# A change to a kernel

A Trainium2 kernel in raw Bass. Each change is traced through the code before it is run; then its result is given, and at the end why.

## The inputs

From the reference program:

~~~python
kernel_name = 'mk_dlrm_tower_d1_rec_r8_1dcc26'
~~~

The reference program's inputs, by name, type and shape:

~~~text
dense_ctx: float32 [512, 16]
ids: int32 [512, 32]
tbl_0: float32 [12500, 256]
tbl_1: float32 [1250, 256]
tbl_2: float32 [12500, 256]
tbl_3: float32 [1000, 256]
tbl_4: float32 [12500, 256]
tbl_5: float32 [1250, 256]
tbl_6: float32 [1250, 256]
tbl_7: float32 [1250, 256]
tbl_8: float32 [1250, 256]
tbl_9: float32 [12500, 256]
tbl_10: float32 [12500, 256]
tbl_11: float32 [1250, 256]
tbl_12: float32 [1000, 256]
tbl_13: float32 [1000, 256]
tbl_14: float32 [1250, 256]
tbl_15: float32 [1250, 256]
tbl_16: float32 [12500, 256]
tbl_17: float32 [12500, 256]
tbl_18: float32 [1250, 256]
tbl_19: float32 [1000, 256]
tbl_20: float32 [12500, 256]
tbl_21: float32 [1250, 256]
tbl_22: float32 [1250, 256]
tbl_23: float32 [1250, 256]
tbl_24: float32 [1000, 256]
tbl_25: float32 [1250, 256]
tbl_26: float32 [1250, 256]
tbl_27: float32 [1250, 256]
tbl_28: float32 [1000, 256]
tbl_29: float32 [1000, 256]
tbl_30: float32 [1000, 256]
tbl_31: float32 [1250, 256]
W_top1: float32 [512, 512]
b_top1: float32 [512]
W_top2: float32 [512, 256]
b_top2: float32 [256]
W_top3: float32 [256, 1]
~~~

## The kernel

This version passes the check below.

~~~python
from contextlib import ExitStack
import concourse.bass as bass
import numpy as np
from concourse import mybir
F32 = mybir.dt.float32
I32 = mybir.dt.int32
ALU = mybir.AluOpType
ACT = mybir.ActivationFunctionType
P = 128
B = 512
F = 32
D = 256
KD = D // P
CTX = 16
H1, H2 = 512, 256
KH1, KH2 = H1 // P, H2 // P
J = P // F
TILES = B // J
PAIRS = TILES // 2
UNIT = 8
UNITS = TILES // UNIT
RING = 8
XT_RING = 8
S = F // 2
Q = 4
MM = S // Q
N = 128
WARM = 14
FIRST = 4
BATCHES = [(0, 32), (32, 32), (64, 32), (96, 32)]
LAST = len(BATCHES) - 1
TURN = [(first + tiles) // 2 + 2 for first, tiles in BATCHES]
LAST_UNIT = UNITS - 1
LAST_PAIR = PAIRS - 1
CELLS = [(j, q) for j in range(J) for q in range(Q)]
DVE_CELLS, ACT_CELLS = CELLS[:9], CELLS[9:]
LAST_CELLS = [CELLS[:7], CELLS[7:13], CELLS[13:]]
LANE = np.arange(F)[:, None]
SLOT = np.arange(S)[None, :]
TAKES_UPPER = np.where(LANE < S, LANE >= SLOT, LANE - S < SLOT)
def ended_unit(p):
    return 2 * p // UNIT if (2 * p + 2) % UNIT == 0 else None
def samples(batch):
    first, tiles = BATCHES[batch]
    return slice(first * J, (first + tiles) * J)
def count(batch):
    return BATCHES[batch][1] * J
def dlrm_tower(nc, table, ids, eye, takes_upper, ctx_t, w1z, w1c, b1, w2, b2, w3, y):
    with ExitStack() as stack:
        def sbuf(name, shape, dt=F32):
            return stack.enter_context(nc.sbuf_tensor(name, shape, dt))
        def psum(name, shape):
            return stack.enter_context(nc.psum_tensor(name, shape, F32))
        def sem(name):
            return stack.enter_context(nc.semaphore(name))
        ids_sb = sbuf("ids_sb", [P, B // J + 1], I32)
        row_number = sbuf("row_number", [P, B // J], I32)
        rows = sbuf("rows", [P, RING, D])
        identity = sbuf("identity", [P, P])
        b1_sb = sbuf("b1_sb", [P, KH1])
        b2_sb = sbuf("b2_sb", [P, KH2])
        w3_sb = sbuf("w3_sb", [P, KH2])
        upper_sb = sbuf("upper_sb", [P, UNIT, S], I32)
        xt = sbuf("xt", [P, XT_RING, 2, KD, P])
        slots = sbuf("slots", [P, 2, UNIT, F])
        z = sbuf("z", [P, MM, B])
        ctx_sb = sbuf("ctx_sb", [CTX, B])
        w1c_sb = sbuf("w1c_sb", [CTX, H1])
        w1z_sb = sbuf("w1z_sb", [P, MM, H1])
        w2_sb = sbuf("w2_sb", [P, KH1, H2])
        h1_sb = sbuf("h1_sb", [P, KH1, N])
        h2_sb = sbuf("h2_sb", [P, KH2, N])
        y_sb = sbuf("y_sb", [1, B])
        xt_ps = [psum(f"xt_ps{i}", [P, 2, KD, P]) for i in range(2)]
        gram_ps = [psum(f"gram_ps{i}", [P, UNIT, J, F]) for i in range(2)]
        mlp_ps = [psum(f"mlp_ps{i}", [P, 4, N]) for i in range(2)]
        ids_loaded = sem("ids_loaded")
        identity_loaded = sem("identity_loaded")
        upper_loaded = sem("upper_loaded")
        ctx_loaded = sem("ctx_loaded")
        w1_loaded = sem("w1_loaded")
        b1_loaded = sem("b1_loaded")
        b2_loaded = sem("b2_loaded")
        w3_loaded = sem("w3_loaded")
        w2_loaded = sem("w2_loaded")
        numbered = sem("numbered")
        rows_landed = [sem(f"rows_landed{i}") for i in range(RING)]
        transposed = sem("pairs_transposed")
        xt_ready = [sem("xt_even_ready"), sem("xt_odd_ready")]
        last_xt_ready = [sem("xt_126_ready"), sem("xt_127_ready")]
        gram_ready = sem("gram_pairs_ready")
        blocks_ready = sem("blocks_ready")
        last_blocks_ready = sem("last_blocks_ready")
        slots_ready = sem("slots_ready")
        z_dve = sem("z_dve")
        z_act = sem("z_act")
        z_pool = sem("z_pool")
        h1_done = sem("h1_done")
        h1_ready = sem("h1_ready")
        h2_done = sem("h2_done")
        h2_ready = sem("h2_ready")
        y_done = sem("y_done")
        y_ready = sem("y_ready")
        y_stored = sem("y_stored")
        def h1_ps(batch, n):
            if batch == LAST and n < 2:
                return xt_ps[n][:, 0, 0, 0:count(batch)]
            if batch == LAST:
                return gram_ps[0][:, UNIT // 2 * (n - 2)].rearrange("p j f -> p (j f)")[:, 0:count(batch)]
            return mlp_ps[n % 2][:, n // 2, 0:count(batch)]
        def tile_ps(n):
            return xt_ps[0][:, 0] if n == TILES - 1 else xt_ps[n // 2 % 2][:, n % 2]
        def product_ps(n):
            if n >= 2 * LAST_PAIR:
                return mlp_ps[0][:, n % 2, :]
            return gram_ps[n // UNIT % 2][:, n % UNIT].rearrange("p j f -> p (j f)")
        def h2_ps(batch, n):
            return mlp_ps[n][:, 2, 0:count(batch)]
        def y_ps(batch):
            return mlp_ps[0][0:1, 3, 0:count(batch)]
        block = stack.enter_context(nc.Block())
        @block.sync
        def _(sp):
            sp.dma_start(ids_sb[:], ids).then_inc(ids_loaded, 16)
            sp.dma_start(identity[:], eye).then_inc(identity_loaded, 16)
            sp.wait_ge(transposed, 1)
            sp.dma_start(upper_sb[:], takes_upper).then_inc(upper_loaded, 16)
            sp.dma_start(ctx_sb[:], ctx_t).then_inc(ctx_loaded, 16)
            sp.dma_start(w1c_sb[:], w1c).then_inc(ctx_loaded, 16)
            sp.dma_start(w1z_sb[:], w1z).then_inc(w1_loaded, 16)
            sp.dma_start(b1_sb[:], b1).then_inc(b1_loaded, 16)
            sp.dma_start(w2_sb[:], w2.rearrange("(k p) n -> p k n", p=P)).then_inc(w2_loaded, 16)
            sp.dma_start(b2_sb[:], b2).then_inc(b2_loaded, 16)
            sp.dma_start(w3_sb[:], w3).then_inc(w3_loaded, 16)
            sp.wait_ge(y_ready, LAST + 1)
            sp.dma_start(y.rearrange("b o -> o b"), y_sb[:]).then_inc(y_stored, 16)
            sp.wait_ge(y_stored, 16)
        def spread(engine, copy, cells, done, u):
            engine.wait_ge(slots_ready, u + 1 if u < LAST_UNIT else u + 2)
            to = z[:].rearrange("p m (g j) -> p m g j", j=J)
            for j, q in cells:
                held = slots[F * j:F * j + F, u % 2, :, 0:S].rearrange("p g (m q) -> p m g q", q=Q)
                last = copy(to[F * q:F * q + F, :, UNIT * u:UNIT * (u + 1), j], held[:, :, :, q])
            last.then_inc(done, 1)
        @block.gpsimd
        def _(pool):
            for n in range(TILES):
                if n in (0, FIRST):
                    pool.wait_ge(numbered, 1 if n == 0 else 2)
                if n >= RING and n % 2 == 0:
                    pool.wait_ge(transposed, (n - RING) // 2 + 1)
                nc.gpsimd.indirect_dma_start(
                    rows[:, n % RING, :], None, table,
                    bass.IndirectOffsetOnAxis(ap=row_number[:, n:n + 1], axis=0),
                ).then_inc(rows_landed[n % RING], 16)
            spread(pool, nc.gpsimd.tensor_copy, LAST_CELLS[2], z_pool, LAST_UNIT)
        def copy_pair(engine, copy, p):
            if p >= XT_RING:
                engine.wait_ge(gram_ready, p - XT_RING + 1)
            engine.wait_ge(transposed, p + 1)
            copy(xt[:, p % XT_RING], xt_ps[p % 2][:]).then_inc(xt_ready[p % 2], 1)
        def copy_last(engine, copy, i):
            engine.wait_ge(gram_ready, LAST_PAIR - XT_RING + 1)
            engine.wait_ge(transposed, LAST_PAIR + 1 + i)
            copy(xt[:, LAST_PAIR % XT_RING, i], tile_ps(2 * LAST_PAIR + i)).then_inc(last_xt_ready[i], 1)
        def take_blocks(engine, copy, quadrants, u, tiles, pairs, done):
            engine.wait_ge(gram_ready, pairs)
            if u >= 2:
                engine.wait_ge(z_dve, u - 1)
                engine.wait_ge(z_act, u - 1)
            for j in quadrants:
                held = gram_ps[u % 2][F * j:F * j + F, tiles, j, :]
                if pairs == PAIRS:
                    held = mlp_ps[0][F * j:F * j + F, 0:2, :].rearrange("p g (j f) -> p g j f", j=J)[:, :, j, :]
                last = copy(slots[F * j:F * j + F, u % 2, tiles, :], held)
            last.then_inc(done, 1)
        ALL, FIRST_SIX, LAST_TWO = slice(0, UNIT), slice(0, UNIT - 2), slice(UNIT - 2, UNIT)
        @block.vector
        def _(dve):
            def take_upper(u, tiles, taken, times):
                dve.wait_ge(upper_loaded, 16)
                dve.wait_ge(taken, times)
                nc.vector.copy_predicated(slots[:, u % 2, tiles, 0:S], upper_sb[:, tiles, :],
                                          slots[:, u % 2, tiles, S:F]).then_inc(slots_ready, 1)
            def relu2(batch, n):
                dve.wait_ge(b2_loaded, 16)
                dve.wait_ge(h2_done, batch * KH2 + (n + 1))
                nc.vector.tensor_scalar(h2_sb[:, n, 0:count(batch)], h2_ps(batch, n), b2_sb[:, n:n + 1], 0.0,
                                        ALU.add, ALU.max).then_inc(h2_ready, 1)
            def keep_y(batch):
                dve.wait_ge(y_done, batch + 1)
                nc.vector.tensor_copy(y_sb[0:1, samples(batch)], y_ps(batch)).then_inc(y_ready, 1)
            def unit(u):
                take_blocks(dve, nc.vector.tensor_copy, (0, 1), u, ALL, UNIT // 2 * (u + 1), blocks_ready)
                take_upper(u, ALL, blocks_ready, 2 * (u + 1))
                spread(dve, nc.vector.tensor_copy, DVE_CELLS, z_dve, u)
            dve.wait_ge(ids_loaded, 16)
            for tiles in (slice(0, FIRST), slice(FIRST, TILES)):
                some = ids_sb[:, tiles]
                nc.vector.tensor_tensor(row_number[:, tiles], some, ids_sb[:, TILES:TILES + 1].broadcast_to(some.shape),
                                        ALU.add).then_inc(numbered, 1)
            for p in range(LAST_PAIR):
                if p % 2 == 0:
                    copy_pair(dve, nc.vector.tensor_copy, p)
                if p and ended_unit(p - 1) is not None:
                    unit(ended_unit(p - 1))
                for batch in range(LAST):
                    if p == TURN[batch] + KH1:
                        for n in range(KH2):
                            relu2(batch, n)
                    if p == TURN[batch] + KH1 + 1:
                        keep_y(batch)
            copy_last(dve, nc.vector.tensor_copy, 0)
            take_blocks(dve, nc.vector.tensor_copy, (0, 1), LAST_UNIT, FIRST_SIX, LAST_PAIR, blocks_ready)
            take_upper(LAST_UNIT, FIRST_SIX, blocks_ready, 2 * UNITS)
            take_blocks(dve, nc.vector.tensor_copy, (0, 1), LAST_UNIT, LAST_TWO, PAIRS, last_blocks_ready)
            take_upper(LAST_UNIT, LAST_TWO, last_blocks_ready, 2)
            spread(dve, nc.vector.tensor_copy, LAST_CELLS[0], z_dve, LAST_UNIT)
            for n in range(KH2):
                relu2(LAST, n)
            keep_y(LAST)
        @block.scalar
        def _(act):
            def relu1(batch, n):
                act.wait_ge(b1_loaded, 16)
                act.wait_ge(h1_done, batch * KH1 + (n + 1))
                nc.scalar.activation(h1_sb[:, n, 0:count(batch)], h1_ps(batch, n), ACT.Relu,
                                     bias=b1_sb[:, n:n + 1]).then_inc(h1_ready, 1)
            def unit(u):
                take_blocks(act, nc.scalar.copy, (2, 3), u, ALL, UNIT // 2 * (u + 1), blocks_ready)
                spread(act, nc.scalar.copy, ACT_CELLS, z_act, u)
            for p in range(LAST_PAIR):
                if p and ended_unit(p - 1) is not None:
                    unit(ended_unit(p - 1))
                if p % 2 == 1:
                    copy_pair(act, nc.scalar.copy, p)
                for batch in range(LAST):
                    if TURN[batch] <= p < TURN[batch] + KH1:
                        relu1(batch, p - TURN[batch])
            take_blocks(act, nc.scalar.copy, (2, 3), LAST_UNIT, FIRST_SIX, LAST_PAIR, blocks_ready)
            copy_last(act, nc.scalar.copy, 1)
            take_blocks(act, nc.scalar.copy, (2, 3), LAST_UNIT, LAST_TWO, PAIRS, last_blocks_ready)
            spread(act, nc.scalar.copy, LAST_CELLS[1], z_act, LAST_UNIT)
            for n in range(KH1):
                relu1(LAST, n)
        @block.tensor
        def _(pe):
            def transpose(n):
                pe.wait_ge(rows_landed[n % RING], 16 * (n // RING + 1))
                for k in range(KD):
                    done = nc.tensor.transpose(tile_ps(n)[:, k, :], rows[:, n % RING, k * P:(k + 1) * P], identity[:])
                return done
            def transposes(p):
                if p >= 2:
                    pe.wait_ge(xt_ready[p % 2], p // 2)
                transpose(2 * p)
                transpose(2 * p + 1).then_inc(transposed, 1)
            def last_transposes():
                pe.wait_ge(xt_ready[1], LAST_PAIR // 2)
                transpose(TILES - 2).then_inc(transposed, 1)
                pe.wait_ge(xt_ready[0], LAST_PAIR // 2 + 1)
                transpose(TILES - 1).then_inc(transposed, 1)
            def product(n):
                for k in range(KD):
                    x = xt[:, n // 2 % XT_RING, n % 2, k, :]
                    done = nc.tensor.matmul(product_ps(n), x, x, start=(k == 0), stop=(k == KD - 1))
                return done
            def gram(p):
                u = 2 * p // UNIT
                pe.wait_ge(xt_ready[p % 2], p // 2 + 1)
                if 2 * p % UNIT == 0 and u >= 2:
                    pe.wait_ge(blocks_ready, 2 * (u - 1))
                product(2 * p)
                product(2 * p + 1).then_inc(gram_ready, 1)
            def last_gram():
                pe.wait_ge(y_ready, LAST)
                pe.wait_ge(last_xt_ready[0], 1)
                product(TILES - 2)
                pe.wait_ge(last_xt_ready[1], 1)
                product(TILES - 1).then_inc(gram_ready, 1)
            def context(batch, n):
                pe.wait_ge(ctx_loaded, 32)
                if batch and n == 0:
                    pe.wait_ge(y_ready, batch)
                nc.tensor.matmul(h1_ps(batch, n), w1c_sb[:, n * P:(n + 1) * P], ctx_sb[:, samples(batch)],
                                 start=True, stop=False)
            def z_complete(batch):
                first, tiles = BATCHES[batch]
                pe.wait_ge(w1_loaded, 16)
                pe.wait_ge(z_dve, (first + tiles) // UNIT)
                pe.wait_ge(z_act, (first + tiles) // UNIT)
                if batch == LAST:
                    pe.wait_ge(z_pool, 1)
            def layer1(batch, n):
                for m in range(MM):
                    done = nc.tensor.matmul(h1_ps(batch, n), w1z_sb[:, m, n * P:(n + 1) * P], z[:, m, samples(batch)],
                                            start=False, stop=(m == MM - 1))
                done.then_inc(h1_done, 1)
            def layer2(batch, n, chunks):
                pe.wait_ge(w2_loaded, 16)
                for k in chunks:
                    pe.wait_ge(h1_ready, batch * KH1 + (k + 1))
                    last = nc.tensor.matmul(h2_ps(batch, n), w2_sb[:, k, n * P:(n + 1) * P],
                                            h1_sb[:, k, 0:count(batch)], start=(k == 0), stop=(k == KH1 - 1))
                    if k == KH1 - 1:
                        last.then_inc(h2_done, 1)
            def layer3(batch):
                pe.wait_ge(w3_loaded, 16)
                for k in range(KH2):
                    pe.wait_ge(h2_ready, batch * KH2 + (k + 1))
                    last = nc.tensor.matmul(y_ps(batch), w3_sb[:, k:k + 1], h2_sb[:, k, 0:count(batch)], start=(k == 0),
                                            stop=(k == KH2 - 1))
                last.then_inc(y_done, 1)
            pe.wait_ge(identity_loaded, 16)
            for p in range(LAST_PAIR):
                transposes(p)
                if p:
                    gram(p - 1)
                for batch in range(LAST):
                    n = p - TURN[batch]
                    if 0 <= n < KH1:
                        if n == 0:
                            z_complete(batch)
                        if n >= 2:
                            pe.wait_ge(h1_ready, batch * KH1 + (n - 1))
                        context(batch, n)
                        layer1(batch, n)
                    if n == KH1:
                        pe.wait_ge(h1_ready, batch * KH1 + KH1)
                        for i in range(KH2):
                            layer2(batch, i, range(KH1))
                    if n == KH1 + 1:
                        layer3(batch)
            gram(LAST_PAIR - 1)
            last_transposes()
            last_gram()
            pe.wait_ge(last_xt_ready[0], 1)
            pe.wait_ge(last_xt_ready[1], 1)
            pe.wait_ge(blocks_ready, 2 * LAST_UNIT)
            for n in range(KH1):
                context(LAST, n)
            for _ in range(WARM):
                nc.tensor.transpose(mlp_ps[1][:, 3, :], identity[:], identity[:])
            z_complete(LAST)
            layer1(LAST, 0)
            for k in range(KH1):
                if k + 1 < KH1:
                    layer1(LAST, k + 1)
                for n in range(KH2):
                    layer2(LAST, n, [k])
            layer3(LAST)
def kernel(**inputs):
    import concourse.bacc as bacc
    from concourse.bass_utils import run_bass_kernel_spmd
    tables = [np.asarray(inputs[f"tbl_{f}"]) for f in range(F)]
    first_row = np.concatenate([[0], np.cumsum([t.shape[0] for t in tables])[:-1]]).astype(np.int32)
    w1 = np.asarray(inputs["W_top1"])
    pair_row = np.zeros((F, F), np.int64)
    pair_row[np.triu_indices(F, k=1)] = np.arange(F * (F - 1) // 2)
    w1z = np.zeros((P, MM, H1), w1.dtype)
    for lane in range(F):
        for slot in range(S):
            other = slot + S * int(TAKES_UPPER[lane, slot])
            if lane != other and not (lane >= S and other == lane - S):
                w1z[F * (slot % Q) + lane, slot // Q] = w1[pair_row[min(lane, other), max(lane, other)]]
    arrays = {
        "table": np.concatenate(tables),
        "ids": np.concatenate([np.asarray(inputs["ids"]).reshape(B // J, P).T, np.tile(first_row, J)[:, None]], axis=1),
        "eye": np.eye(P, dtype=np.float32),
        "takes_upper": np.repeat(np.tile(TAKES_UPPER.astype(np.int32), (J, 1))[:, None, :], UNIT, axis=1),
        "ctx_t": np.ascontiguousarray(np.asarray(inputs["dense_ctx"]).T),
        "w1z": w1z,
        "w1c": np.ascontiguousarray(w1[F * (F - 1) // 2:]),
        "b1": np.ascontiguousarray(np.asarray(inputs["b_top1"]).reshape(KH1, P).T),
        "w2": np.asarray(inputs["W_top2"]),
        "b2": np.ascontiguousarray(np.asarray(inputs["b_top2"]).reshape(KH2, P).T),
        "w3": np.ascontiguousarray(np.asarray(inputs["W_top3"]).reshape(KH2, P).T),
    }
    nc = bacc.Bacc("TRN2", target_bir_lowering=False, num_devices=1)
    drams = [nc.dram_tensor(f"in_{name}", a.shape, mybir.dt.from_np(a.dtype), kind="ExternalInput").ap()
             for name, a in arrays.items()]
    y = nc.dram_tensor("out_y", (B, 1), F32, kind="ExternalOutput").ap()
    dlrm_tower(nc, *drams, y)
    result = run_bass_kernel_spmd(nc, [{f"in_{name}": a for name, a in arrays.items()}], core_ids=[0])
    return result.results[0]["out_y"]
~~~

## The check

Each version is built for the chip and then run in the instruction-level simulator with its race detector on. The run must end, and the outputs must be finite and agree with the reference within bounds. A version can fail by a data race, a semaphore race, a deadlock, NaN or inf, wrong values, a read of memory that it has not written, or a refusal by the build. The simulator fills memory that was never written with NaN and refuses most reads of bytes that still belong to an earlier tile.

## Change 1, to the kernel above

~~~diff
--- before.py
+++ after.py
@@ -33,7 +33,6 @@
 LAST_UNIT = UNITS - 1
 LAST_PAIR = PAIRS - 1
 CELLS = [(j, q) for j in range(J) for q in range(Q)]
-DVE_CELLS, ACT_CELLS = CELLS[:9], CELLS[9:]
 LAST_CELLS = [CELLS[:7], CELLS[7:13], CELLS[13:]]
 LANE = np.arange(F)[:, None]
 SLOT = np.arange(S)[None, :]
@@ -86,7 +85,7 @@
         numbered = sem("numbered")
         rows_landed = [sem(f"rows_landed{i}") for i in range(RING)]
         transposed = sem("pairs_transposed")
-        xt_ready = [sem("xt_even_ready"), sem("xt_odd_ready")]
+        xt_ready = sem("xt_pairs_ready")
         last_xt_ready = [sem("xt_126_ready"), sem("xt_127_ready")]
         gram_ready = sem("gram_pairs_ready")
         blocks_ready = sem("blocks_ready")
@@ -158,16 +157,13 @@
             if p >= XT_RING:
                 engine.wait_ge(gram_ready, p - XT_RING + 1)
             engine.wait_ge(transposed, p + 1)
-            copy(xt[:, p % XT_RING], xt_ps[p % 2][:]).then_inc(xt_ready[p % 2], 1)
+            copy(xt[:, p % XT_RING], xt_ps[p % 2][:]).then_inc(xt_ready, 1)
         def copy_last(engine, copy, i):
             engine.wait_ge(gram_ready, LAST_PAIR - XT_RING + 1)
             engine.wait_ge(transposed, LAST_PAIR + 1 + i)
             copy(xt[:, LAST_PAIR % XT_RING, i], tile_ps(2 * LAST_PAIR + i)).then_inc(last_xt_ready[i], 1)
         def take_blocks(engine, copy, quadrants, u, tiles, pairs, done):
             engine.wait_ge(gram_ready, pairs)
-            if u >= 2:
-                engine.wait_ge(z_dve, u - 1)
-                engine.wait_ge(z_act, u - 1)
             for j in quadrants:
                 held = gram_ps[u % 2][F * j:F * j + F, tiles, j, :]
                 if pairs == PAIRS:
@@ -191,17 +187,15 @@
                 dve.wait_ge(y_done, batch + 1)
                 nc.vector.tensor_copy(y_sb[0:1, samples(batch)], y_ps(batch)).then_inc(y_ready, 1)
             def unit(u):
-                take_blocks(dve, nc.vector.tensor_copy, (0, 1), u, ALL, UNIT // 2 * (u + 1), blocks_ready)
-                take_upper(u, ALL, blocks_ready, 2 * (u + 1))
-                spread(dve, nc.vector.tensor_copy, DVE_CELLS, z_dve, u)
+                take_blocks(dve, nc.vector.tensor_copy, range(J), u, ALL, UNIT // 2 * (u + 1), blocks_ready)
+                take_upper(u, ALL, blocks_ready, u + 1)
+                spread(dve, nc.vector.tensor_copy, CELLS, z_dve, u)
             dve.wait_ge(ids_loaded, 16)
             for tiles in (slice(0, FIRST), slice(FIRST, TILES)):
                 some = ids_sb[:, tiles]
                 nc.vector.tensor_tensor(row_number[:, tiles], some, ids_sb[:, TILES:TILES + 1].broadcast_to(some.shape),
                                         ALU.add).then_inc(numbered, 1)
             for p in range(LAST_PAIR):
-                if p % 2 == 0:
-                    copy_pair(dve, nc.vector.tensor_copy, p)
                 if p and ended_unit(p - 1) is not None:
                     unit(ended_unit(p - 1))
                 for batch in range(LAST):
@@ -212,7 +206,7 @@
                         keep_y(batch)
             copy_last(dve, nc.vector.tensor_copy, 0)
             take_blocks(dve, nc.vector.tensor_copy, (0, 1), LAST_UNIT, FIRST_SIX, LAST_PAIR, blocks_ready)
-            take_upper(LAST_UNIT, FIRST_SIX, blocks_ready, 2 * UNITS)
+            take_upper(LAST_UNIT, FIRST_SIX, blocks_ready, LAST_UNIT + 2)
             take_blocks(dve, nc.vector.tensor_copy, (0, 1), LAST_UNIT, LAST_TWO, PAIRS, last_blocks_ready)
             take_upper(LAST_UNIT, LAST_TWO, last_blocks_ready, 2)
             spread(dve, nc.vector.tensor_copy, LAST_CELLS[0], z_dve, LAST_UNIT)
@@ -226,17 +220,12 @@
                 act.wait_ge(h1_done, batch * KH1 + (n + 1))
                 nc.scalar.activation(h1_sb[:, n, 0:count(batch)], h1_ps(batch, n), ACT.Relu,
                                      bias=b1_sb[:, n:n + 1]).then_inc(h1_ready, 1)
-            def unit(u):
-                take_blocks(act, nc.scalar.copy, (2, 3), u, ALL, UNIT // 2 * (u + 1), blocks_ready)
-                spread(act, nc.scalar.copy, ACT_CELLS, z_act, u)
             for p in range(LAST_PAIR):
-                if p and ended_unit(p - 1) is not None:
-                    unit(ended_unit(p - 1))
-                if p % 2 == 1:
-                    copy_pair(act, nc.scalar.copy, p)
+                copy_pair(act, nc.scalar.copy, p)
                 for batch in range(LAST):
                     if TURN[batch] <= p < TURN[batch] + KH1:
                         relu1(batch, p - TURN[batch])
+            act.wait_ge(z_dve, LAST_UNIT - 1)
             take_blocks(act, nc.scalar.copy, (2, 3), LAST_UNIT, FIRST_SIX, LAST_PAIR, blocks_ready)
             copy_last(act, nc.scalar.copy, 1)
             take_blocks(act, nc.scalar.copy, (2, 3), LAST_UNIT, LAST_TWO, PAIRS, last_blocks_ready)
@@ -252,13 +241,12 @@
                 return done
             def transposes(p):
                 if p >= 2:
-                    pe.wait_ge(xt_ready[p % 2], p // 2)
+                    pe.wait_ge(xt_ready, p - 1)
                 transpose(2 * p)
                 transpose(2 * p + 1).then_inc(transposed, 1)
             def last_transposes():
-                pe.wait_ge(xt_ready[1], LAST_PAIR // 2)
+                pe.wait_ge(xt_ready, LAST_PAIR)
                 transpose(TILES - 2).then_inc(transposed, 1)
-                pe.wait_ge(xt_ready[0], LAST_PAIR // 2 + 1)
                 transpose(TILES - 1).then_inc(transposed, 1)
             def product(n):
                 for k in range(KD):
@@ -267,9 +255,9 @@
                 return done
             def gram(p):
                 u = 2 * p // UNIT
-                pe.wait_ge(xt_ready[p % 2], p // 2 + 1)
+                pe.wait_ge(xt_ready, p + 1)
                 if 2 * p % UNIT == 0 and u >= 2:
-                    pe.wait_ge(blocks_ready, 2 * (u - 1))
+                    pe.wait_ge(blocks_ready, u - 1)
                 product(2 * p)
                 product(2 * p + 1).then_inc(gram_ready, 1)
             def last_gram():
@@ -288,8 +276,8 @@
                 first, tiles = BATCHES[batch]
                 pe.wait_ge(w1_loaded, 16)
                 pe.wait_ge(z_dve, (first + tiles) // UNIT)
-                pe.wait_ge(z_act, (first + tiles) // UNIT)
                 if batch == LAST:
+                    pe.wait_ge(z_act, 1)
                     pe.wait_ge(z_pool, 1)
             def layer1(batch, n):
                 for m in range(MM):
@@ -336,7 +324,7 @@
             last_gram()
             pe.wait_ge(last_xt_ready[0], 1)
             pe.wait_ge(last_xt_ready[1], 1)
-            pe.wait_ge(blocks_ready, 2 * LAST_UNIT)
+            pe.wait_ge(blocks_ready, LAST_UNIT)
             for n in range(KH1):
                 context(LAST, n)
             for _ in range(WARM):
~~~

### Trace

1. The diff, hunk by hunk.
 - `DVE_CELLS, ACT_CELLS` goes.
 - The `xt_ready` pair becomes one semaphore, `xt_pairs_ready`.
 - `copy_pair` increments that one. `take_blocks` loses its waits on `z_dve` and `z_act` (buffer `slots`).
 - DVE `unit` takes `range(J)` quadrants, waits `blocks_ready >= u + 1`, and spreads all 16 `CELLS`. DVE loses `copy_pair`.
 - DVE tail: `take_upper(..., blocks_ready, LAST_UNIT + 2)`.
 - ACT loses `unit`, copies every pair, and gains `act.wait_ge(z_dve, LAST_UNIT - 1)`.
 - PE waits change: `transposes` to `p - 1`, `last_transposes` to `LAST_PAIR`, `gram` to `p + 1` and `blocks_ready, u - 1`.
 - `z_complete` waits `z_act` only for the last batch. The tail waits `blocks_ready, LAST_UNIT`.

2. Constants: TILES 128, PAIRS 64, UNITS 16, LAST_UNIT 15, LAST_PAIR 63, `XT_RING` 8. Does any use of the dropped names remain? `DVE_CELLS` and `ACT_CELLS` were used only in the two `unit` functions, both altered. `xt_ready[...]` is gone from `copy_pair`, `transposes`, `last_transposes` and `gram`. No stale name.

3. `xt_ready` counts. ACT alone increments, for p = 0..62, total 63. `transposes(2)` overwrites `xt_ps[0]` and waits 1, pair 0 copied. `transposes(30)` waits 29, pair 28 copied. `transposes(62)` waits 61, pair 60 copied. `gram(0)` waits 1 and `gram(62)` waits 63. `last_transposes` waits 63, so pairs 61 (`xt_ps[1]`) and 62 (`xt_ps[0]`) are both out before tiles 126 and 127 go in. Only one engine increments, so each value names one copy.

4. xt ring. `copy_pair` for p = 8 waits `gram_ready >= 1`; for p = 62 it waits 55, pair 54 consumed. DVE's `copy_last` waits 56, pair 55, which held slot 7. Closed.

5. Does losing the `z_dve` wait in `take_blocks` let DVE overwrite `slots[u % 2]` early? Unit u's copies follow `spread` of unit u-2 on the same queue, and in between `spread(u-1)` waited `slots_ready >= u`, raised by `take_upper(u-1)`, issued after `spread(u-2)`. The Trainium skill's PSUM page gives VectorE a strict FIFO queue. The overwrite is behind the read. Before unit 15, ACT writes quadrants 2 and 3 of `slots[:, 1]`; `z_dve >= 14` means units 0..13 have spread, unit 13 being the last holder of parity 1. Closed for ACT as well.

6. `slots_ready`: 15 from units 0..14, then two in the tail, total 17; `spread` for unit 15 waits `u + 2` = 17. `z_act` gets a single increment from ACT's tail `spread`, and `z_complete(LAST)` waits 1. For batch 0, `z_dve >= 4` covers all cells of units 0..3, since DVE now does all 16. For the last batch, 16 is reached by the tail spread. These counts agree.

7. `blocks_ready` counts. Units 0..14 on DVE give one each. The tail then gives one from DVE and one from ACT, total 17. Tail wait `LAST_UNIT + 2` = 17 needs all. PE `gram` for unit 2 waits 1 (unit 0 taken); for unit 15 waits 14 (unit 13 taken).

8. Two engines now feed `blocks_ready` near the end. Can ACT's tail increment arrive before DVE's for unit 14? DVE's wait there is `take_upper(14, ALL, blocks_ready, 15)`. ACT's tail requires `z_dve >= 14` (unit 13 spread) and `gram_ready >= 63`. `gram(62)` needs `xt_ready >= 63`, all ACT copies; its unit gate at pair 60 is `blocks_ready >= 14`, satisfied by units 0..13. The pair copies need `transposed` and `gram_ready` only.

9. Other chains from DVE's unit 14 to ACT or PE: DVE calls `unit(14)` at p = 60. Batch 2 has TURN 50, with `relu2` at p = 54 and `keep_y` at 55, all earlier on DVE. `z_complete(2)` wants `z_dve >= 12`. PE's `last_transposes` needs only `xt_ready`. Nothing after unit 13 on DVE gates pairs 60..62 or ACT's tail.

10. Thus, after 14, the value 15 can come from ACT's `last.then_inc(done, 1)` for quadrants 2 and 3 of unit 15, or from DVE's copy for unit 14. If ACT's comes first, DVE's wait for 15 is satisfied while its own four copies may be in flight, and `copy_predicated` reads `slots[:, 0]` they write. The Vector page of the Trainium skill warns that queue order on VectorE does not make a same-engine read-after-write safe without a semaphore.

11. Was this closed in the earlier code? There unit 14 waited for 30; ACT's units 14 and 15 over a base of 28 would also reach 30. But ACT's tail needed `gram_ready` 63, hence `xt_ready[0]` from DVE's `copy_pair(62)`, which sat after `unit(14)` and its wait in DVE's stream. Moving the even copies to ACT removes that ordering, and the new `act.wait_ge(z_dve, LAST_UNIT - 1)` stops one unit short of restoring it.

12. PE's tail wait `blocks_ready >= 15` has the same two possible sources. It protects `gram_ps[0]`, which unit 14 reads and `h1_ps(LAST, 2)` and `h1_ps(LAST, 3)` write. The preceding `last_xt_ready[0]` comes from DVE's `copy_last`, queued after unit 14, so the data there are ordered, though the count is ambiguous.

13. Deadlock: ACT finishes all pair copies before its new `z_dve` wait. `relu1` at p = 18 needs `z_dve` 4, from DVE at p = 16, which needs `gram_ready` 16, available before PE's pair 18. DVE's `relu2` at p = 22 needs PE's `layer2` at p = 22, whose `gram(21)` needs only `blocks_ready` 4 at unit 5's first pair, from unit 3 at DVE's p = 16. No cycle.

14. Operand legality: `range(J)` copies start at partitions 0, 32, 64 and 96 for both source and destination, and every spread cell is an SBUF copy of the earlier kind on DVE.

15. Forecast: indices, rings and totals hold, but the wait for 15 on `blocks_ready` can be met by two unordered increments, one from ACT's unit 15 and one from DVE's unit 14. The stale read of `slots` is a consequence of that ambiguity, so a semaphore race is the likeliest first report, ahead of a data race.

Verdict before the run: it fails with a semaphore race (chance of passing: 8 in 100).

### Result

The version failed with a semaphore race.

~~~text
SemaphoreRace: Activation (I-1175) increments semaphore 123:blocks_ready from 15 to 16 and is not ordered after DVE (I-904)'s wait for it >= 15, which can be met by DVE (I-901) (incremented it to 15) and also by this update: on hardware the wait may pass after either.
~~~

## Trying a fix

Steps 10 and 11 found it. I-901 is DVE's unit 14 increment, I-904 the `take_upper` wait for 15, I-1175 ACT's unit 15 increment. ACT must wait for unit 14's spread; that single wait also orders its increment after those counted by PE's tail wait.

~~~diff
--- before.py
+++ after.py
@@ -226,5 +226,5 @@
                     if TURN[batch] <= p < TURN[batch] + KH1:
                         relu1(batch, p - TURN[batch])
-            act.wait_ge(z_dve, LAST_UNIT - 1)
+            act.wait_ge(z_dve, LAST_UNIT)
             take_blocks(act, nc.scalar.copy, (2, 3), LAST_UNIT, FIRST_SIX, LAST_PAIR, blocks_ready)
             copy_last(act, nc.scalar.copy, 1)
~~~

`z_dve` reaches 15 only after DVE's wait for 15, `take_upper(14)` and unit 14's spread, so ACT's tail increment follows both that wait and the count PE needs. Totals stay 17 for `blocks_ready` and 16 for `z_dve`. Deadlock is the added risk, but unit 14 needs only `gram_ready >= 60`, and ACT issues every pair copy before this wait. A hidden second fault elsewhere remains a small risk. Chance of passing: 93 in 100.

The patched version passed the check.

The run confirms that the order added for ACT's tail removes the race without a deadlock; it does not show chip behaviour, since the patched version was not run on a chip. The patch cures the fault but gives up overlap of unit 14's spread with ACT's `FIRST_SIX` copies. "ACT must wait for unit 14's spread" is too strong: a wait for `slots_ready >= 15`, added beside the wait for `z_dve >= 14`, would suffice, though it was not run. "needs only `gram_ready >= 60`" omits `upper_loaded`.

## Why change 1 failed

The rule comes from the message: a wait that one update can meet must not also be satisfiable, in its place, by another update unordered with it. An increment that a `>=` wait did not count is safe when it is ordered after the wait, or after the increments counted.

On a chip, an early ACT increment would free `copy_predicated` while DVE's own copies into `slots` may not be visible; the Trainium skill's Vector page says a same-engine read-after-write needs a semaphore or an intervening op. Harm is possible there; not run.

In the passing kernel, `copy_pair(62)` sat on DVE behind unit 14's wait, and ACT's tail needed it through `gram_ready`.

The trace in hindsight. The forecast was right for the right cause. Steps 8 to 10 decided it, and step 11 correctly found one chain that ordered the two before.

Step 9's `z_dve >= 12` for `z_complete(2)` recounts as (64 + 32) / 8 = 12. Totals recount as 17 for `blocks_ready` and 17 for `slots_ready`. Step 9 is too wide in two clauses. `last_transposes` also waits for `rows_landed`, and ACT's `LAST_TWO` copies need `gram_ready` 64, which `last_gram` raises only after DVE's `copy_last`, queued behind unit 14. The clause holds for ACT's `FIRST_SIX` copies, the ones that raise `blocks_ready`, so the forecast is untouched. Step 13's "needs only" is also too wide: `gram(21)` waits for `xt_ready >= 22`, which ACT's `copy_pair(21)` raises before `relu1` at that `p`, so no cycle follows.

The result settles that ACT's increment is unordered with DVE's wait for 15. The message does not name PE's wait for 15 of step 12. In the failing version either engine may make the fifteenth increment, but the two `last_xt_ready` waits just before PE's wait follow both DVE's unit 14 and ACT's `FIRST_SIX` increments, so that ambiguity does no harm there. In the patched version DVE's units 0 to 14 make the first 15 increments, and ACT's comes after them. No step rested on left-out lines.

To carry over. When work moves between engines, list every incrementer of each semaphore concerned and check that each increment is ordered after every wait that does not count it, or after the increments that the wait counts, the last units included.
